# A change to a kernel

A Trainium2 kernel in raw Bass. Each change is traced through the code before it is run; then its result is given, and at the end why.

## The inputs

The reference program's inputs, by name, type and shape:

~~~text
x: float32 [16, 256, 2048]
ctx_4096: float32 [16, 256, 2048]
L0_xattn_Wq: float32 [512, 256]
L0_xattn_Wk: float32 [512, 256]
L0_xattn_Wv: float32 [512, 256]
L0_xattn_Wo: float32 [256, 512]
L0_xattn_bo: float32 [256]
L0_xattn_g: float32 [1, 256, 1]
L0_ffn_W_res: float32 [16, 2048]
L0_ffn_W_pre: float32 [4, 2048]
L0_ffn_W_post: float32 [4, 2048]
L0_ffn_H_res_base: float32 [4, 4]
L0_ffn_H_pre_base: float32 [4]
L0_ffn_H_post_base: float32 [4]
L0_ffn_gate: float32 [1]
L0_ffn_W_branch: float32 [512, 512]
~~~

## The kernel

This version passes the check below. Parts that the changes do not touch are left out, as marked.

~~~python
from contextlib import ExitStack
import concourse.bass as bass
from concourse import mybir
ALU = mybir.AluOpType
ACT = mybir.ActivationFunctionType
AX_X = mybir.AxisListType.X
F32 = mybir.dt.float32
F32R = mybir.dt.float32r
P = 128
BANK = 512
LN_EPS = 1e-5
NORM_FLOOR = 1e-12
STREAMS = 4
SINKHORN_ITERS = 50
SINKHORN_TAU = 0.1
RMS_EPS = 1.1920929e-07
DIM_HEAD = 64
REFRESH = 10
GROUPS = (4, 4, 4, 3, 1)
class Passed:
    def __init__(self, engine):
        self.engine, self.got = engine, {}
    def wait_ge(self, sem, value):
        if value > self.got.get(sem, 0):
            self.got[sem] = value
            self.engine.wait_ge(sem, value)
def xattn_ffn(nc, x, ctx, ctx_t, x_t, wq_t, wk_t, wv_t, wo_t, bo, g, w_maps_t, base, gate, w_branch, streams, coef_rows, bias_rows, out):
    NB, C, N = x.shape
    HID = wq_t.shape[1]
    CT = C // P
    NT = N // P
    DT = HID // P
    HEADS = HID // DIM_HEAD
    NQ = N // BANK
    PER = NT // NQ
    COLS = N // STREAMS
    KT = COLS // P
    MAPS = w_maps_t.shape[1]
    RES = STREAMS * STREAMS
    TMAX = max(GROUPS) * CT
    FIRST = [sum(GROUPS[:n]) for n in range(len(GROUPS))]
    GROUP_OF = [n for n, size in enumerate(GROUPS) for _ in range(size)]
    SCALE = DIM_HEAD ** -0.5
    PAIRS = NT // 2
    STEPS = NT + 9
    FG = DT * NQ + NT
    QB = 3
    TOK = 24
    PARTS = STREAMS + 1
    ONES = TOK * PARTS
    MIX_TILES = [[(FIRST[n] * C + at, min(TOK, size * C - at)) for at in range(0, size * C, TOK)]
                 for n, size in enumerate(GROUPS)]
    LOADS = 3
    def keys_of(b):
        return [(half, b, r, i) for r in range(DT) for half in "AB" for i in range(NQ)]
    def places_of(b):
        return keys_of(b) + [("Q", b, i) for i in range(STEPS)]
    order_of_places = [p for b in range(NB) for p in places_of(b)]
    place_ahead = dict(zip(order_of_places[1:], order_of_places))
    TAIL = ("T", NB)
    tasks = {}
    def put(place, *task):
        tasks.setdefault(place, []).append(task)
    for b in range(NB):
        keys = keys_of(b)
        if b:
            put(keys[0], "norm", b - 1)
            put(keys[3], "logits", b - 1)
        for i in range(NQ):
            put(keys[5 + i], "stat", b, i)
            put(keys[8 + 2 * i], "xmap", b, i)
        put(keys[9], "mean", b)
        for ct in range(CT):
            for i in range(NQ):
                put(keys[11 + 8 * ct + 2 * i], "center", b, ct, i)
        put(keys[12], "wq", b)
        if b + 1 < NB:
            put(keys[20], "load", b + 1)
        if b:
            put(keys[4], "pre", b - 1, 0)
            put(keys[5], "pre", b - 1, 1)
            put(keys[6], "pre", b - 1, 2)
            for ct in range(CT):
                for ph in range(6):
                    put(keys[8 + 9 * ct + ph + (ph > 2)], "y", b - 1, ct, ph)
    put(TAIL, "norm", NB - 1)
    put(TAIL, "logits", NB - 1)
    for ph in range(3):
        put(TAIL, "pre", NB - 1, ph)
    for ct in range(CT):
        for ph in range(6):
            put(TAIL, "y", NB - 1, ct, ph)
    SINK = 5 + 2 * (SINKHORN_ITERS - 1) + 2 * 5 + 3
    def spread(items, window):
        for n, task in enumerate(items):
            put(window[n * len(window) // len(items)], *task)
    starts = [order_of_places.index(keys_of(FIRST[gr] + GROUPS[gr])[4]) if gr + 1 < len(GROUPS) else len(order_of_places)
              for gr in range(len(GROUPS))]
    ends = [starts[gr] + (starts[gr + 1] - starts[gr]) * 3 // 5 for gr in range(len(GROUPS) - 1)]
    mix_number = 0
    mixes = []
    for gr in range(len(GROUPS)):
        mixes.append([("mix", mix_number + n) for n in range(len(MIX_TILES[gr]))])
        mix_number += len(MIX_TILES[gr])
    for gr in range(len(GROUPS) - 1):
        spread([("sink", gr)] * SINK, order_of_places[starts[gr]:ends[gr]])
        put(order_of_places[ends[gr]], "coefs", gr)
        last = ends[gr + 1] if gr + 2 < len(GROUPS) else len(order_of_places)
        some = order_of_places[ends[gr] + 3:last]
        spread(mixes[gr][:len(some)], some)
        left = mixes[gr][len(some):]
    for n in range(SINK):
        for task in left[n * len(left) // SINK:(n + 1) * len(left) // SINK]:
            put(TAIL, *task)
        put(TAIL, "sink", len(GROUPS) - 1)
    put(TAIL, "coefs", len(GROUPS) - 1)
    for task in mixes[-1]:
        put(TAIL, *task)
    TB = {}
    tb_at = {}
    SCALAR_READS, VECTOR_READS = {}, {}
    def use_tb(place, *name):
        TB[name] = len(TB)
        tb_at.setdefault(place, []).append(name)
        mine = SCALAR_READS if name[0] in ("fg", "pre", "y", "mix") else VECTOR_READS
        mine[name] = len(mine) + 1
    def use_tb_behind(place):
        for task in tasks.get(place, ()):
            if task[0] == "y" and task[3] == 3:
                use_tb(place, "pre", *task[1:3])
            elif task[0] == "y" and task[3] == 5:
                use_tb(place, "y", *task[1:3])
            elif task[0] == "mix":
                use_tb(place, "mix", task[1])
    for place in order_of_places:
        kind, b = place[0], place[1]
        if kind == "A":
            r, i = place[2:]
            if r >= 2 and i < 3:
                use_tb(place, "chain", b, r - 2, i)
            use_tb_behind(place)
            if r >= 1 and i >= 2:
                use_tb(place, "fg", b * FG + (r - 1) * NQ + i - 2)
        elif kind == "B":
            r, i = place[2:]
            if r >= 1 and i < 2:
                use_tb(place, "fg", b * FG + (r - 1) * NQ + i + 2)
            if r == DT - 1 and i >= 1:
                use_tb(place, "fg", b * FG + r * NQ + i - 1)
            use_tb_behind(place)
        else:
            i = place[2]
            if i < 3:
                use_tb(place, "chain", b, DT - 2, i)
            if 2 <= i < 5:
                use_tb(place, "chain", b, DT - 1, i - 2)
            if i == 0:
                use_tb(place, "fg", b * FG + DT * NQ - 1)
            if 4 <= i < NT + 4:
                use_tb(place, "fg", b * FG + DT * NQ + i - 4)
            use_tb_behind(place)
    use_tb_behind(TAIL)
    tb_names = list(TB)
    mix_tiles = [tile for tiles in MIX_TILES for tile in tiles]
    group_of_mix = [n for n, tiles in enumerate(MIX_TILES) for _ in tiles]
    stack = ExitStack()
    with stack:
        def sb(name, shape, dt=F32):
            return stack.enter_context(nc.sbuf_tensor(name, shape, dt))
        def sem(name):
            return stack.enter_context(nc.semaphore(name))
# ... lines 172 to 174 left out
        s_spill = [sem(f"s_spill{i}") for i in range(NQ)]
        s_mixld = [sem(f"s_mixld{i}") for i in range(LOADS)]
        s_coef = [sem(f"s_coef{i}") for i in range(2)]
        s_yst = [sem(f"s_yst{i}") for i in range(CT)]
# ... lines 179 to 253 left out
        y_sb = [sb(f"y_sb{i}", [P, COLS]) for i in range(CT)]
        mix_ld = [sb(f"mix_ld{i}", [P, COLS]) for i in range(LOADS)]
        mix_co = [sb(f"mix_co{i}", [P, STREAMS]) for i in range(LOADS)]
        mix_w = [sb(f"mix_w{i}", [P, TOK, STREAMS]) for i in range(LOADS)]
        mix_mask = sb("mix_mask", [P, TOK])
        mix_out = [sb(f"mix_out{i}", [P, COLS]) for i in range(2)]
        squares = sb("squares", [P, C], mybir.dt.bfloat16)
# ... lines 261 to 289 left out
        big_t = stack.enter_context(nc.psum_tensor("big", [P, 4, BANK], F32))
        big = [big_t[:, i, :] for i in range(4)]
        tb = [stack.enter_context(nc.psum_tensor(f"tb{i}", [P, BANK], F32)) for i in range(2)]
        kc_bank = stack.enter_context(nc.psum_tensor("kc_bank", [P, BANK], F32))
        misc = stack.enter_context(nc.psum_tensor("misc", [P, BANK], F32))
        x_maps = [misc[:, ct * MAPS:(ct + 1) * MAPS] for ct in range(CT)]
        on_maps = [misc[:, (CT + ct) * MAPS:(CT + ct + 1) * MAPS] for ct in range(CT)]
        def kl_count(b, dt, i):
            return (b * DT + dt) * NQ + i + 1
        def slot(b):
            return GROUP_OF[b] % 2 * TMAX + (b - FIRST[GROUP_OF[b]]) * CT
        def quarter(i):
            return slice(i * BANK, (i + 1) * BANK)
        def quarter_tiles(i):
            return slice(i * PER, (i + 1) * PER)
        def wait_read(w, n):
            name = tb_names[n]
            if name in SCALAR_READS:
                w.wait_ge(s_tba, SCALAR_READS[name])
            else:
                w.wait_ge(s_tbv, VECTOR_READS[name])
        SK_ACTS = 5 + 3 * -(-(SINKHORN_ITERS - 1) // REFRESH) + 1
        CONSTS = 11
        SK_STEPS = 3 + 1 + 4 + 1 + 3 + sum(
            6 * min(REFRESH, SINKHORN_ITERS - d) - 1 + 4 for d in range(1, SINKHORN_ITERS, REFRESH)) + 7 + 5
        def sync_program(e):
            w = Passed(e)
# ... lines 317 to 327 left out
            ]
            def load_ctx(b, i):
                if b:
                    w.wait_ge(s_ctx[i], b * 16)
                if b >= 2:
                    w.wait_ge(s_kl, kl_count(b - 2, DT - 1, NQ - 1))
                nc.sync.dma_start(ctx_sb[b % 2][:, :, quarter(i)],
                                  ctx[b].rearrange("(t p) n -> p t n", p=P)[:, :, quarter(i)]).then_inc(s_ctx[i], 16)
            def load_ctxt(b, i):
                if b:
                    w.wait_ge(s_use, (b - 1) * FG + (DT - 1) * NQ + i + 1)
                nc.sync.dma_start(ctxt[:, quarter_tiles(i), :],
                                  ctx_t[b].rearrange("(t p) c -> p t c", p=P)[:, quarter_tiles(i), :]).then_inc(s_ctxt[i], 16)
            def load_x_t(b, i):
                if b:
                    w.wait_ge(s_xm, (b - 1) * NQ + i + 1)
                nc.sync.dma_start(x_tr[:, quarter_tiles(i), :],
                                  x_t[b].rearrange("(t p) c -> p t c", p=P)[:, quarter_tiles(i), :]).then_inc(s_xt[i], 16)
            def load_x(b, i):
                if b:
                    w.wait_ge(s_x[i], b * 16)
                if b >= 2:
                    w.wait_ge(s_spill[i], (b - 1) * 16)
                    w.wait_ge(s_rst, (b - 2) * NQ + i + 1)
                    w.wait_ge(s_xp, (b - 1) * CT * 3)
                nc.sync.dma_start(x_sb[b % 2][:, :, quarter(i)],
                                  x[b].rearrange("(t p) n -> p t n", p=P)[:, :, quarter(i)]).then_inc(s_x[i], 16)
            def spill(b, i):
                w.wait_ge(s_res, (b * PAIRS + 2 * i + 2) * CT)
                nc.sync.dma_start(streams[b * C:(b + 1) * C, i, :].rearrange("(t p) n -> p t n", p=P),
                                  x_sb[b % 2][:, :, quarter(i)]).then_inc(s_spill[i], 16)
            def behind(place):
                for task in tasks.get(place, ()):
                    if task[0] == "load":
                        for i in range(NQ):
                            load_x(task[1], i)
                            load_x_t(task[1], i)
                            load_ctx(task[1], i)
                    elif task[0] == "y" and task[3] == 5:
                        b, ct = task[1:3]
                        w.wait_ge(s_tba, SCALAR_READS["y", b, ct])
                        nc.sync.dma_start(streams[b * C + ct * P:b * C + (ct + 1) * P, STREAMS, :], y_sb[ct][:]).then_inc(
                            s_yst[ct], 16)
                    elif task[0] == "coefs":
                        store_coefs(task[1])
                        for n, gr in enumerate(group_of_mix):
                            if gr == task[1] and mix_tiles[n][0] - FIRST[gr] * C < 2 * TOK:
                                load_mix(n)
                    elif task[0] == "mix":
                        n = task[1]
                        if n + 2 < len(mix_tiles) and group_of_mix[n + 2] == group_of_mix[n]:
                            load_mix(n + 2)
                        store_mix(n)
            def store_coefs(gr):
                tokens = slice(FIRST[gr] * C, (FIRST[gr] + GROUPS[gr]) * C)
                T = GROUPS[gr] * CT
                w.wait_ge(s_skd, (gr + 1) * SK_STEPS)
                if gr:
                    for i in range(2):
                        w.wait_ge(s_coef[i], gr * 16)
                nc.sync.dma_start(coef_rows[tokens].rearrange("(t p) s i -> p t s i", p=P), coef_all[:, 0:T]).then_inc(
                    s_coef[0], 16)
                nc.sync.dma_start(bias_rows[tokens].rearrange("(t p) i -> p t i", p=P), bias_all[:, 0:T]).then_inc(
                    s_coef[1], 16)
            def load_mix(n):
                first, count = mix_tiles[n]
                gr = group_of_mix[n]
                k = n % LOADS
                b = (first + count - 1) // C
                for i in range(NQ):
                    w.wait_ge(s_spill[i], (b + 1) * 16)
                for ct in range(CT):
                    w.wait_ge(s_yst[ct], (b + 1) * 16)
                for i in range(2):
                    w.wait_ge(s_coef[i], (gr + 1) * 16)
                if n >= LOADS:
                    w.wait_ge(s_tb, TB["mix", n - LOADS] + 1)
                else:
                    w.wait_ge(s_const, CONSTS)
                tokens = slice(first, first + count)
                nc.sync.dma_start(mix_ld[k][0:count * PARTS, :], streams[tokens].rearrange("c s n -> (c s) n")).then_inc(
                    s_mixld[k], 16)
                nc.sync.dma_start(mix_co[k][0:count * PARTS, :], coef_rows[tokens].rearrange("c s i -> (c s) i")).then_inc(
                    s_mixld[k], 16)
                nc.sync.dma_start(mix_w[k][ONES:ONES + 1, 0:count, :], bias_rows[tokens].rearrange("(a c) i -> a c i", a=1)
                                  ).then_inc(s_mixld[k], 16)
            def store_mix(n):
                first, count = mix_tiles[n]
                w.wait_ge(s_tba, SCALAR_READS["mix", n])
                nc.sync.dma_start(out[first:first + count].rearrange("c i n -> (c i) n"),
                                  mix_out[n % 2][0:count * STREAMS, :]).then_inc(s_out[n % 2], 16)
            first = 7
            for i in [first, *[k for k in range(len(small)) if k != first]]:
                if i == first:
                    load_ctx(0, 0)
                d, s = small[i]
                nc.sync.dma_start(d, s).then_inc(s_small[i], 16)
                if i == first:
# ... lines 426 to 431 left out
            for b in range(NB):
                for place in keys_of(b):
                    behind(place)
                for i in range(STEPS):
# ... lines 436 to 439 left out
                    behind(("Q", b, i))
            behind(TAIL)
            for i in range(2):
                w.wait_ge(s_out[i], (len(mix_tiles) + 1 - i) // 2 * 16)
            for i in range(NQ):
                w.wait_ge(s_spill[i], NB * 16)
        def tensor_program(e):
            w = Passed(e)
            def take_tb(*name):
                n = TB[name]
                if n >= 2:
                    wait_read(w, n - 2)
                return tb[n % 2]
            def key_logits(b, dt, i):
                if dt:
                    w.wait_ge(s_kexp, kl_count(b, dt - 1, i))
                else:
                    w.wait_ge(s_small[7], 16)
                    w.wait_ge(s_ctx[i], (b + 1) * 16)
                    if b and i < 2:
                        w.wait_ge(s_qsub, (b - 1) * NT + NT - 1 + i)
                    elif b:
                        w.wait_ge(s_scl, ((b - 1) * PAIRS + PAIRS - 3 + i) * 2)
                for ct in range(CT):
# ... lines 464 to 466 left out
            def key_transpose(b, dt, i):
                n = b * FG + dt * NQ + i
                bank = take_tb("fg", n)
                w.wait_ge(s_kexp, kl_count(b, dt, i))
                w.wait_ge(s_const, 2)
                for j in range(PER):
                    at = (i * PER + j) * P
                    t = nc.tensor.transpose(bank[:, j * P:(j + 1) * P], k_exp[:, at:at + P], ident[:])
                t.then_inc(s_tb, 1)
            def key_context(b, dt, i):
                n = b * FG + dt * NQ + i
                if i == 0 and dt:
                    w.wait_ge(s_kcr, b * DT + dt)
                elif i == 0 and b:
                    w.wait_ge(s_res, b * PAIRS * 2)
                if dt == 0:
# ... lines 483 to 489 left out
            def chain(b, dt, k):
                n = b * DT + dt
                bank = take_tb("chain", b, dt, k)
                if k == 0:
                    w.wait_ge(s_kcr, n + 1)
                    for j in range(CT):
                        t = nc.tensor.transpose(bank[:, j * P:(j + 1) * P], chain_raw[:, j * P:(j + 1) * P], ident[:])
                elif k == 1:
                    w.wait_ge(s_small[5], 16)
                    w.wait_ge(s_tbv, VECTOR_READS["chain", b, dt, 0])
                    for ct in range(CT):
                        t = nc.tensor.matmul(bank[:, 0:P], wv[:, ct, dt * P:(dt + 1) * P], chain_t[:, ct * P:(ct + 1) * P],
                                             start=ct == 0, stop=ct == CT - 1)
                else:
                    w.wait_ge(s_small[6], 16)
                    w.wait_ge(s_tbv, VECTOR_READS["chain", b, dt, 1])
                    t = nc.tensor.matmul(bank[:, 0:C], chain_m[:], wo[:, dt, :], start=True, stop=True)
                t.then_inc(s_tb, 1)
            def query_logits(b, i):
                n = b * NT + i
                if i >= 2:
                    w.wait_ge(s_qsub, n - 1)
                else:
                    w.wait_ge(s_kexp, kl_count(b, DT - 1, i))
                w.wait_ge(s_cent, (b + 1) * CT * NQ)
                w.wait_ge(s_wq, (b + 1) * CT)
                for ct in range(CT):
                    t = nc.tensor.matmul(big[i % 2], x_sb[b % 2][:, ct, i * P:(i + 1) * P], wqs[:, ct, :], start=ct == 0,
                                         stop=ct == CT - 1)
                t.then_inc(s_ql, 1)
            def query_transpose(b, i):
                n = b * FG + DT * NQ + i
                p = b * PAIRS + i // 2
                bank = take_tb("fg", n)
                w.wait_ge(s_qn, p + 1)
                for j in range(DT):
                    t = nc.tensor.transpose(bank[:, j * P:(j + 1) * P], q_sb[p % QB][:, i % 2, j * P:(j + 1) * P], ident[:])
                t.then_inc(s_tb, 1)
            def attention_out(b, i):
# ... lines 529 to 531 left out
                if i % 2 == 0:
                    if p < 2:
                        w.wait_ge(s_kexp, kl_count(b, DT - 1, 2 + p))
                    else:
                        w.wait_ge(s_scl, (b * PAIRS + p - 1) * 2)
                w.wait_ge(s_tba, SCALAR_READS["fg", n])
# ... lines 538 to 542 left out
            def return_pair(b, p):
                n = b * PAIRS + p
                if p:
                    w.wait_ge(s_res, n * 2)
                else:
                    w.wait_ge(s_kcr, (b + 1) * DT)
                w.wait_ge(s_scl, (n + 1) * 2)
                for ct in range(CT):
                    for j in range(2):
                        at = ct * 2 * P + j * P
                        nc.tensor.transpose(kc_bank[:, at:at + P], on[j][:, ct * P:(ct + 1) * P], ident[:])
                for j in range(2):
                    for ct in range(CT):
# ... lines 556 to 558 left out
            def maps_of_x(b, q):
                w.wait_ge(s_xt[q], (b + 1) * 16)
                if q == 0:
                    w.wait_ge(s_small[4], 16)
                    w.wait_ge(s_lg, b)
                    w.wait_ge(s_ready, 6)
                for j in range(PER):
                    for ct in range(CT):
                        t = nc.tensor.matmul(x_maps[ct], x_tr[:, q * PER + j, ct * P:(ct + 1) * P], wmap[:, q * PER + j, :],
                                             start=q == 0 and j == 0 and ct == 0, stop=False)
                t.then_inc(s_xm, 1)
            def behind(place):
                for task in tasks.get(place, ()):
                    if task[0] == "xmap":
                        maps_of_x(*task[1:])
                    elif task[0] == "y" and task[3] == 3:
                        b, ct = task[1:3]
                        bank = take_tb("pre", b, ct)
# ... lines 577 to 579 left out
                        t.then_inc(s_tb, 1)
                    elif task[0] == "y" and task[3] == 5:
                        b, ct = task[1:3]
                        bank = take_tb("y", b, ct)
# ... lines 584 to 588 left out
                        t.then_inc(s_tb, 1)
                    elif task[0] == "mix":
                        n = task[1]
                        k = n % LOADS
                        count = mix_tiles[n][1]
                        bank = take_tb("mix", n)
                        w.wait_ge(s_mixld[k], (n // LOADS + 1) * 48)
                        w.wait_ge(s_blk, n + 1)
                        weights = mix_w[k][0:ONES + 1, 0:count, :].rearrange("p c i -> p (c i)")
                        t = nc.tensor.matmul(bank[0:count * STREAMS, :], weights, mix_ld[k][0:ONES + 1, :], start=True, stop=True)
                        t.then_inc(s_tb, 1)
            w.wait_ge(s_const, 6)
# ... lines 601 to 604 left out
            for b in range(NB):
                for r in range(DT):
                    for i in range(NQ):
                        if r or not b:
                            key_logits(b, r, i)
                        if r >= 2 and i < 3:
# ... lines 611 to 623 left out
                for i in range(STEPS):
# ... lines 625 to 640 left out
                    if b + 1 < NB and i in (16, 17, 21, 23):
                        key_logits(b + 1, 0, (16, 17, 21, 23).index(i))
                    if 4 <= i < NT + 4:
                        query_transpose(b, i - 4)
                    behind(("Q", b, i))
            behind(TAIL)
        def vector_program(e):
            w = Passed(e)
# ... lines 649 to 662 left out
            def read_banks(place):
                for name in tb_at.get(place, ()):
                    if name[0] == "chain":
                        chain_bank(*name[1:])
            def chain_bank(b, dt, k):
# ... lines 668 to 671 left out
                if k == 0:
                    nc.vector.tensor_copy(chain_t[:], bank[:, 0:C]).then_inc(s_tbv, 1)
                elif k == 1:
                    w.wait_ge(s_const, 5)
                    nc.vector.tensor_tensor(chain_m[:], bank[:, 0:P], head_mask[:], ALU.mult).then_inc(s_tbv, 1)
                else:
                    if b:
                        w.wait_ge(s_use, b * FG)
                    nc.vector.tensor_tensor(merged[:, dt, :], bank[:, 0:C], bo_heads[:], ALU.add).then_inc(s_tbv, 1)
            def key_max(b, dt, i):
                w.wait_ge(s_kl, kl_count(b, dt, i))
                nc.vector.tensor_reduce(kmax[:, 1 + i:2 + i], big[i], AX_X, ALU.max).then_inc(s_kmax, 1)
            def key_max_all(b, dt):
                w.wait_ge(s_kmax, kl_count(b, dt, NQ - 1))
                n = b * DT + dt
                if n:
                    w.wait_ge(s_kexp, n * NQ)
                nc.vector.tensor_reduce(kmax[:, 0:1], kmax[:, 1:1 + NQ], AX_X, ALU.max, negate=True).then_inc(s_kneg, 1)
            def key_sum(b, dt):
                n = b * DT + dt
                w.wait_ge(s_kexp, kl_count(b, dt, NQ - 1))
                nc.vector.tensor_reduce(ksum[:, NQ:NQ + 1], ksum[:, 0:NQ], AX_X, ALU.add).then_inc(s_ksum, 1)
                w.wait_ge(s_ksum, 2 * n + 1)
                nc.vector.reciprocal(ksum[:, NQ + 1:NQ + 2], ksum[:, NQ:NQ + 1]).then_inc(s_ksum, 1)
            def context_out(b, dt):
                n = b * DT + dt
                w.wait_ge(s_use, b * FG + dt * NQ + NQ)
                w.wait_ge(s_ksum, 2 * n + 2)
                if n:
                    w.wait_ge(s_tb, TB["chain", (n - 1) // DT, (n - 1) % DT, 0] + 1)
                nc.vector.tensor_scalar(chain_raw[:], kc_bank[:, 0:C], ksum[:, NQ + 1:NQ + 2], None,
                                        ALU.mult).then_inc(s_kcr, 1)
            def quarter_stats(target, b, i):
                for ct in range(CT):
                    t = nc.vector.bn_stats(target[:, ct, i, :], x_sb[b % 2][:, ct, quarter(i)])
                return t
            def row_stats(target, source):
                for ct in range(CT):
                    t = nc.vector.bn_aggr(target[:, ct, :], source[:, ct, :, :].rearrange("p a b -> p (a b)"))
                return t
            def first_stats(b, i):
                w.wait_ge(s_x[i], (b + 1) * 16)
                quarter_stats(stats1, b, i).then_inc(s_st, 1)
            def first_mean(b):
                w.wait_ge(s_st, 7 * b + 4)
                row_stats(mv1, stats1).then_inc(s_st, 1)
                w.wait_ge(s_st, 7 * b + 5)
                if b:
                    w.wait_ge(s_n2, 6 * b)
                    w.wait_ge(s_cent, b * CT * NQ)
                    w.wait_ge(s_r1, b)
                nc.vector.tensor_scalar(neg_m1[:], mv1[:, :, 0], -1.0, None, ALU.mult).then_inc(s_st, 1)
                nc.vector.tensor_scalar(var1[:], mv1[:, :, 1], LN_EPS, None, ALU.add).then_inc(s_st, 1)
# ... lines 725 to 764 left out
            def query_max(b, i):
                w.wait_ge(s_ql, b * NT + i + 1)
                nc.vector.tensor_reduce(qmax[:, i % 2, :], big[i % 2].rearrange(heads, d=DIM_HEAD), AX_X,
                                        ALU.max).then_inc(s_qmax, 1)
            def query_subtract(b, i):
                n = b * NT + i
                p = b * PAIRS + i // 2
                w.wait_ge(s_qmax, n + 1)
                if p >= QB:
                    last = (p - QB) * 2 + 1
                    w.wait_ge(s_tb, TB["fg", last // NT * FG + DT * NQ + last % NT] + 1)
                nc.vector.tensor_tensor(q_sb[p % QB][:, i % 2, :].rearrange(heads, d=DIM_HEAD),
                                        big[i % 2].rearrange(heads, d=DIM_HEAD),
                                        qmax[:, i % 2, :].unsqueeze(2).broadcast_to([P, HEADS, DIM_HEAD]),
                                        ALU.subtract).then_inc(s_qsub, 1)
            def query_sum(b, p):
                n = b * PAIRS + p
                w.wait_ge(s_half, n + 1)
                nc.vector.tensor_reduce(qsum[:, p % 2, 0, :], qhalf[:], AX_X, ALU.add).then_inc(s_qsum, 1)
                w.wait_ge(s_qsum, 2 * n + 1)
                if n >= 2:
                    w.wait_ge(s_qn, n - 1)
                nc.vector.reciprocal(qsum[:, p % 2, 1, :], qsum[:, p % 2, 0, :]).then_inc(s_qsum, 1)
            def floor_pair(b, p):
                n = b * PAIRS + p
                w.wait_ge(s_sq, 2 * n + 2)
                if n >= 2:
                    w.wait_ge(s_rnorm, n - 1)
                nc.vector.tensor_scalar(nrm[:, p % 2, 1, :], nrm[:, p % 2, 0, :], NORM_FLOOR * NORM_FLOOR, None,
                                        ALU.max).then_inc(s_floor, 1)
# ... lines 795 to 809 left out
            def step(instruction):
                instruction.then_inc(s_skd, 1)
                skd[0] += 1
                w.wait_ge(s_skd, skd[0])
            def sinkhorn(gr):
                T = GROUPS[gr] * CT
# ... lines 816 to 822 left out
                def over_j(v):
                    return v.unsqueeze(2).broadcast_to([P, T, STREAMS, STREAMS])
                def over_i(v):
                    return v.unsqueeze(3).broadcast_to([P, T, STREAMS, STREAMS])
                def by_column(m):
                    return m.rearrange("p t i j -> p t j i")
                def over_streams(v):
                    return v.unsqueeze(2).broadcast_to([P, T, STREAMS])
                w.wait_ge(s_lg, first + GROUPS[gr])
                if gr:
                    for i in range(2):
# ... lines 834 to 860 left out
                while done < SINKHORN_ITERS:
                    w.wait_ge(s_ska, acts)
                    rounds = min(REFRESH, SINKHORN_ITERS - done)
                    for r in range(rounds):
                        if r:
                            step(nc.vector.tensor_tensor(skw, skp, over_j(skb), ALU.mult))
                        step(nc.vector.tensor_reduce(skr, skw if r else skp, AX_X, ALU.add))
                        step(nc.vector.reciprocal(ska, skr))
                        yield
# ... lines 870 to 884 left out
                flat = skp.rearrange("p t i j -> p t (i j)")
                mixed = coef_all[:, 0:T, 0:STREAMS, :]
                kept = coef_all[:, 0:T].rearrange("p t s i -> p t (s i)")[:, :, 0:RES:STREAMS + 1]
                post = coef_all[:, 0:T, STREAMS, :]
# ... lines 889 to 891 left out
                step(nc.vector.tensor_reduce(skr, skp, AX_X, ALU.add))
                step(nc.vector.tensor_tensor(mixed, skp.rearrange("p t i j -> p t j i"),
                                             r2_all[:, tiles].unsqueeze(2).unsqueeze(3).broadcast_to([P, T, STREAMS, STREAMS]),
                                             ALU.mult))
                step(nc.vector.tensor_scalar(kept, kept, 1.0, None, ALU.add))
                step(nc.vector.tensor_tensor(skr, skr, over_streams(nmur_all[:, tiles]), ALU.mult))
                step(nc.vector.tensor_tensor(bias, skr, over_streams(m1_all[:, tiles]), ALU.add))
                yield
                cols = slice(RES + STREAMS, RES + 2 * STREAMS)
# ... lines 901 to 907 left out
                yield
            def pre_weights(b, ph):
                tiles = slice(b * CT, (b + 1) * CT)
                source = lg[:, slot(b):slot(b) + CT, RES:RES + STREAMS]
                def wide(v):
                    return v.unsqueeze(2).broadcast_to([P, CT, STREAMS])
                if ph == 0:
                    w.wait_ge(s_lg, b + 1)
                    if b:
# ... lines 917 to 920 left out
                    nc.vector.tensor_tensor(pre[:], source, wide(pre_s[:, :, 0]), ALU.subtract).then_inc(s_prd, 1)
                elif ph == 1:
                    w.wait_ge(s_pre, b + 1)
                    nc.vector.tensor_reduce(pre_s[:, :, 0], pre[:], AX_X, ALU.add).then_inc(s_prd, 1)
                    w.wait_ge(s_prd, 6 * b + 3)
                    nc.vector.reciprocal(pre_s[:, :, 1], pre_s[:, :, 0]).then_inc(s_prd, 1)
                else:
                    w.wait_ge(s_prd, 6 * b + 4)
                    nc.vector.tensor_tensor(pre[:], pre[:], wide(pre_s[:, :, 1]), ALU.mult).then_inc(s_prd, 1)
                    w.wait_ge(s_prd, 6 * b + 5)
                    nc.vector.tensor_tensor(pre[:], pre[:], wide(r2_all[:, tiles]), ALU.mult).then_inc(s_prd, 1)
            running = {}
            def add_stream(b, ct, j):
                n = b * CT + ct
                w.wait_ge(s_xpa, n + 1)
                w.wait_ge(s_xp, n * 3 + j - 1)
                nc.vector.scalar_tensor_tensor(
                    out=x_pre[:], in0=x_sb[b % 2][:, ct, quarter(j)], scalar=pre[:, ct, j:j + 1], in1=x_pre[:],
                    op0=ALU.mult, op1=ALU.add).then_inc(s_xp, 1)
            def behind(place):
                for task in tasks.get(place, ()):
                    if task[0] == "norm":
                        norm_rows(task[1])
                    elif task[0] == "logits":
                        logits(task[1])
                    elif task[0] == "stat":
                        first_stats(*task[1:])
                    elif task[0] == "mean":
                        first_mean(task[1])
                    elif task[0] == "sink":
                        gr = task[1]
                        if gr not in running:
                            running[gr] = sinkhorn(gr)
                        next(running[gr], None)
                    elif task[0] == "pre":
                        pre_weights(*task[1:])
                    elif task[0] == "y" and task[3] == 1:
                        add_stream(task[1], task[2], 1)
                    elif task[0] == "y" and task[3] == 2:
                        add_stream(task[1], task[2], 2)
                        add_stream(task[1], task[2], 3)
            for b in range(NB):
                for r in range(DT):
                    for i in range(NQ):
                        place = ("A", b, r, i)
                        if i and (r or not b):
                            key_max(b, r, i - 1)
                        read_banks(place_ahead.get(place))
                        behind(place)
                    if r or not b:
                        key_max(b, r, NQ - 1)
                        key_max_all(b, r)
# ... lines 973 to 979 left out
                for i in range(STEPS):
# ... lines 981 to 994 left out
                    if b + 1 < NB and i in (17, 18, 22, 24):
                        key_max(b + 1, 0, (17, 18, 22, 24).index(i))
                    behind(place)
                if b + 1 < NB:
                    key_max_all(b + 1, 0)
            read_banks(order_of_places[-1])
            behind(TAIL)
        def scalar_program(e):
            w = Passed(e)
            def key_exp(b, dt, i):
                n = b * DT + dt
                w.wait_ge(s_kneg, n + 1)
                if n:
                    w.wait_ge(s_tb, TB["fg", b * FG + dt * NQ - NQ + i if dt else (b - 1) * FG + (DT - 1) * NQ + i] + 1)
                    w.wait_ge(s_ksum, 2 * n)
                nc.scalar.activation(k_exp[:, i * BANK:(i + 1) * BANK], big[i], ACT.Exp, bias=kmax[:, 0:1],
                                     accum_out=ksum[:, i:i + 1]).then_inc(s_kexp, 1)
            def turn(k):
                n = TB["fg", k]
                w.wait_ge(s_tb, n + 1)
                if k >= 3:
                    w.wait_ge(s_use, k - 2)
                nc.scalar.copy(turned[k % 3][:], tb[n % 2][:]).then_inc(s_tba, 1)
            def query_exp(b, p):
                n = b * PAIRS + p
                w.wait_ge(s_qsub, 2 * n + 2)
                nc.scalar.activation(q_sb[n % QB][:], q_sb[n % QB][:], ACT.Exp).then_inc(s_qexp, 1)
            def square_pair(b, p):
                n = b * PAIRS + p
                k = p % 2
                w.wait_ge(s_use, b * FG + DT * NQ + 2 * p + 2)
                if n >= 2:
                    w.wait_ge(s_floor, n - 1)
                for j in range(2):
                    if n or j:
                        w.wait_ge(s_sq, 2 * n + j)
                    nc.scalar.activation(squares[:], big[2 + k][:, j * C:(j + 1) * C], ACT.Square,
                                         accum_out=nrm[:, k, 0, j:j + 1]).then_inc(s_sq, 1)
            def scale_pair(b, p):
                n = b * PAIRS + p
                k = p % 2
                w.wait_ge(s_rnorm, n + 1)
                if n:
                    w.wait_ge(s_ret, n)
                for j in range(2):
                    nc.scalar.activation(on[j][:], big[2 + k][:, j * C:(j + 1) * C], ACT.Copy,
                                         scale=nrm[:, k, 2, j:j + 1]).then_inc(s_scl, 1)
            def center(b, ct, i):
                w.wait_ge(s_st, 7 * b + 6)
                rows = x_sb[b % 2][:, ct, quarter(i)]
                nc.scalar.activation(rows, rows, ACT.Identity, bias=neg_m1[:, ct:ct + 1]).then_inc(s_cent, 1)
            def start_pre(b, ct):
                n = b * CT + ct
                w.wait_ge(s_prd, 6 * b + 6)
                if n:
                    w.wait_ge(s_tb, TB["pre", (n - 1) // CT, (n - 1) % CT] + 1)
                nc.scalar.activation(x_pre[:], x_sb[b % 2][:, ct, quarter(0)], ACT.Identity, bias=nmur_all[:, n:n + 1],
                                     scale=pre[:, ct, 0:1]).then_inc(s_xpa, 1)
            def pre_out(b, ct):
                n = TB["pre", b, ct]
                w.wait_ge(s_tb, n + 1)
                nc.scalar.copy(pre_t[:], tb[n % 2][:]).then_inc(s_tba, 1)
            def y_out(b, ct):
                n = TB["y", b, ct]
                w.wait_ge(s_tb, n + 1)
                if b:
                    w.wait_ge(s_yst[ct], b * 16)
                nc.scalar.copy(y_sb[ct][:], tb[n % 2][:]).then_inc(s_tba, 1)
            def mix_bank(n):
                m = TB["mix", n]
                rows = mix_tiles[n][1] * STREAMS
                w.wait_ge(s_tb, m + 1)
                if n >= 2:
                    w.wait_ge(s_out[n % 2], n // 2 * 16)
                nc.scalar.copy(mix_out[n % 2][0:rows, :], tb[m % 2][0:rows, :]).then_inc(s_tba, 1)
            def sinkhorn(gr):
                T = GROUPS[gr] * CT
                skp, skw, ska, skb, skr = (a[:, 0:T] for a in (skp_all, skw_all, ska_all, skb_all, skr_all))
                post = coef_all[:, 0:T, STREAMS, :]
                def function(target, source, func, count):
                    w.wait_ge(s_skd, count)
                    nc.scalar.activation(target, source, func).then_inc(s_ska, 1)
                d = gr * SK_STEPS + 3
# ... lines 1078 to 1091 left out
                done = 1
                while done < SINKHORN_ITERS:
                    rounds = min(REFRESH, SINKHORN_ITERS - done)
                    done += rounds
                    d += 6 * rounds - 1
# ... lines 1097 to 1112 left out
            def behind(place):
                for task in tasks.get(place, ()):
                    if task[0] == "sink":
                        gr = task[1]
                        if gr not in running:
                            running[gr] = sinkhorn(gr)
                        next(running[gr], None)
                    elif task[0] == "pre" and task[2] == 0:
                        b = task[1]
                        w.wait_ge(s_prd, 6 * b + 2)
                        nc.scalar.activation(pre[:], pre[:], ACT.Exp).then_inc(s_pre, 1)
                    elif task[0] == "y" and task[3] == 0:
                        start_pre(*task[1:3])
                    elif task[0] == "y" and task[3] == 3:
                        pre_out(*task[1:3])
                    elif task[0] == "y" and task[3] == 5:
                        y_out(*task[1:3])
                    elif task[0] == "mix":
                        mix_bank(task[1])
                    elif task[0] == "center":
                        center(*task[1:])
            w.wait_ge(s_small[3], 16)
            nc.scalar.activation(gates[:, 1:2], gates[:, 0:1], ACT.Exp, scale=-1.0).then_inc(s_sig, 1)
            for b in range(NB):
# ... lines 1137 to 1148 left out
                for i in range(STEPS):
# ... lines 1150 to 1159 left out
                    behind(("Q", b, i))
            behind(TAIL)
        def pool_program(e):
            w = Passed(e)
# ... lines 1164 to 1178 left out
            nc.gpsimd.affine_select(out=mix_mask[:], in_=mix_mask[:], compare_op=ALU.is_ge, fill=0.0, base=0,
                                    pattern=[[-PARTS, TOK]], channel_multiplier=1).then_inc(s_const, 1)
            w.wait_ge(s_const, 9)
            nc.gpsimd.affine_select(out=mix_mask[:], in_=mix_mask[:], compare_op=ALU.is_ge, fill=0.0, base=PARTS - 1,
                                    pattern=[[PARTS, TOK]], channel_multiplier=-1).then_inc(s_const, 1)
            for k in range(LOADS):
                w.wait_ge(s_const, 10)
                last = nc.gpsimd.memset(mix_ld[k][:], 1.0)
            last.then_inc(s_const, 1)
            w.wait_ge(s_const, 11)
            def scale_wq(b):
                w.wait_ge(s_r1, b + 1)
                w.wait_ge(s_small[8], 16)
                if b:
                    w.wait_ge(s_ql, b * NT)
                for ct in range(CT):
                    nc.gpsimd.tensor_scalar(wqs[:, ct, :], wq[:, ct, :], r1[:, ct:ct + 1], None, ALU.mult).then_inc(s_wq, 1)
            def mix_matrix(n):
                k = n % LOADS
                w.wait_ge(s_mixld[k], (n // LOADS + 1) * 48)
                nc.gpsimd.tensor_tensor(mix_w[k][0:ONES, :, :], mix_mask[0:ONES, :].unsqueeze(2).broadcast_to([ONES, TOK, STREAMS]),
                                        mix_co[k][0:ONES, :].unsqueeze(1).broadcast_to([ONES, TOK, STREAMS]),
                                        ALU.mult).then_inc(s_blk, 1)
            def query_half(b, p):
                n = b * PAIRS + p
                exps = q_sb[n % QB].rearrange("p t (h d) -> p (t h) d", d=DIM_HEAD)
                w.wait_ge(s_qexp, n + 1)
                if n:
                    w.wait_ge(s_qsum, 2 * n - 1)
                nc.gpsimd.tensor_tensor(qhalf[:], exps[:, :, 0:DIM_HEAD // 2], exps[:, :, DIM_HEAD // 2:DIM_HEAD],
                                        ALU.add).then_inc(s_half, 1)
            def query_normalise(b, p):
                n = b * PAIRS + p
                exps = q_sb[n % QB].rearrange("p t (h d) -> p (t h) d", d=DIM_HEAD)
                w.wait_ge(s_qsum, 2 * n + 2)
                w.wait_ge(s_half, n + 1)
                nc.gpsimd.tensor_tensor(exps, exps,
                                        qsum[:, p % 2, 1, :].unsqueeze(2).broadcast_to([P, 2 * HEADS, DIM_HEAD]),
                                        ALU.mult).then_inc(s_qn, 1)
            def reciprocal_norm(b, p):
                n = b * PAIRS + p
                k = p % 2
                w.wait_ge(s_floor, n + 1)
                if n >= 2:
                    w.wait_ge(s_scl, 2 * (n - 1))
                nc.gpsimd.tensor_tensor(nrm[:, k, 2, :], nrm[:, k, 1, :], half_power[:], ALU.pow).then_inc(s_rnorm, 1)
            def behind(place):
                for task in tasks.get(place, ()):
                    b = task[1]
                    if task[0] == "norm":
                        w.wait_ge(s_n2, 6 * b + 3)
                        nc.gpsimd.tensor_tensor(r2_all[:, b * CT:(b + 1) * CT], var2[:, 0, :], half_power[:],
                                                ALU.pow).then_inc(s_r2, 1)
                        if b:
                            w.wait_ge(s_lg, b)
                        nc.gpsimd.tensor_tensor(rr[:], var2[:, 1, :], half_power[:], ALU.pow).then_inc(s_r2, 1)
                    elif task[0] == "mean":
                        w.wait_ge(s_st, 7 * b + 7)
                        nc.gpsimd.tensor_tensor(r1[:], var1[:], half_power[:], ALU.pow).then_inc(s_r1, 1)
                    elif task[0] == "mix":
                        n = task[1]
                        if n == 0 or group_of_mix[n - 1] != group_of_mix[n]:
                            mix_matrix(n)
                        if n + 1 < len(mix_tiles) and group_of_mix[n + 1] == group_of_mix[n]:
                            mix_matrix(n + 1)
                    elif task[0] == "wq":
                        scale_wq(b)
            for b in range(NB):
                for place in keys_of(b):
                    behind(place)
                for i in range(STEPS):
                    if i >= 8 and i % 2 == 0 and i < NT + 8:
                        reciprocal_norm(b, (i - 8) // 2)
                    if i >= 3 and i % 2 and i < NT + 3:
                        query_normalise(b, (i - 3) // 2)
                    if i >= 2 and i % 2 == 0 and i < NT + 2:
                        query_half(b, (i - 2) // 2)
                    behind(("Q", b, i))
            behind(TAIL)
        nc.scalar.preload_act_table_set("natural_log_exp_and_others")
        block = stack.enter_context(nc.Block())
        @block.sync
        def _(e):
            sync_program(e)
        @block.tensor
        def _(e):
            tensor_program(e)
        @block.vector
        def _(e):
            vector_program(e)
        @block.scalar
        def _(e):
            scalar_program(e)
        @block.gpsimd
        def _(e):
            pool_program(e)
def kernel(x, ctx_4096, L0_xattn_Wq, L0_xattn_Wk, L0_xattn_Wv, L0_xattn_Wo, L0_xattn_bo, L0_xattn_g, L0_ffn_W_res,
           L0_ffn_W_pre, L0_ffn_W_post, L0_ffn_H_res_base, L0_ffn_H_pre_base, L0_ffn_H_post_base, L0_ffn_gate,
           L0_ffn_W_branch):
    import numpy as np
    import concourse.bacc as bacc
    from concourse.bass_utils import run_bass_kernel_spmd
    host = {
        "x": x,
        "ctx": ctx_4096,
        "ctx_t": np.swapaxes(ctx_4096, 1, 2),
        "x_t": np.swapaxes(x, 1, 2),
        "wq_t": np.transpose(L0_xattn_Wq),
        "wk_t": np.transpose(L0_xattn_Wk),
        "wv_t": np.transpose(L0_xattn_Wv),
# ... lines 1289 to 1298 left out
    for name, a in host.items():
        a = np.ascontiguousarray(a)
        arrays[f"in_{name}"] = a
        aps.append(nc.dram_tensor(f"in_{name}", a.shape, mybir.dt.from_np(a.dtype), kind="ExternalInput").ap())
    shape = tuple(x.shape)
    tokens, cols = shape[0] * shape[1], shape[2] // STREAMS
    for name, dims in (("streams", (tokens, STREAMS + 1, cols)), ("coef_rows", (tokens, STREAMS + 1, STREAMS)),
                       ("bias_rows", (tokens, STREAMS))):
        aps.append(nc.dram_tensor(name, dims, F32, kind="Internal").ap())
    out = nc.dram_tensor("out_0", shape, F32, kind="ExternalOutput").ap()
    aps.append(out.rearrange("b c (i n) -> (b c) i n", i=STREAMS))
    xattn_ffn(nc, *aps)
    r = run_bass_kernel_spmd(nc, [arrays], core_ids=[0])
    return r.results[0]["out_0"]
~~~

## The check

Each version is built for the chip and then run in the instruction-level simulator with its race detector on. The run must end, and the outputs must be finite and agree with the reference within bounds. A version can fail by a data race, a semaphore race, a deadlock, NaN or inf, wrong values, a read of memory that it has not written, or a refusal by the build. The simulator fills memory that was never written with NaN and refuses most reads of bytes that still belong to an earlier tile.

## Change 1, to the kernel above

~~~diff
--- before.py
+++ after.py
@@ -16,7 +16,7 @@
 RMS_EPS = 1.1920929e-07
 DIM_HEAD = 64
 REFRESH = 10
-GROUPS = (4, 4, 4, 3, 1)
+GROUPS = (4, 4, 4, 2, 2)
 class Passed:
     def __init__(self, engine):
         self.engine, self.got = engine, {}
@@ -50,7 +50,7 @@
     ONES = TOK * PARTS
     MIX_TILES = [[(FIRST[n] * C + at, min(TOK, size * C - at)) for at in range(0, size * C, TOK)]
                  for n, size in enumerate(GROUPS)]
-    LOADS = 3
+    LOADS, AHEAD = 6, 4
     def keys_of(b):
         return [(half, b, r, i) for r in range(DT) for half in "AB" for i in range(NQ)]
     def places_of(b):
@@ -67,7 +67,7 @@
             put(keys[0], "norm", b - 1)
             put(keys[3], "logits", b - 1)
         for i in range(NQ):
-            put(keys[5 + i], "stat", b, i)
+            put(keys[4 + i], "stat", b, i)
             put(keys[8 + 2 * i], "xmap", b, i)
         put(keys[9], "mean", b)
         for ct in range(CT):
@@ -75,14 +75,14 @@
                 put(keys[11 + 8 * ct + 2 * i], "center", b, ct, i)
         put(keys[12], "wq", b)
         if b + 1 < NB:
-            put(keys[20], "load", b + 1)
+            put(keys[25], "load", b + 1)
         if b:
             put(keys[4], "pre", b - 1, 0)
             put(keys[5], "pre", b - 1, 1)
             put(keys[6], "pre", b - 1, 2)
             for ct in range(CT):
                 for ph in range(6):
-                    put(keys[8 + 9 * ct + ph + (ph > 2)], "y", b - 1, ct, ph)
+                    put(keys[((10, 12, 13, 14, 15, 16), (18, 20, 21, 22, 23, 24))[ct][ph]], "y", b - 1, ct, ph)
     put(TAIL, "norm", NB - 1)
     put(TAIL, "logits", NB - 1)
     for ph in range(3):
@@ -91,30 +91,36 @@
         for ph in range(6):
             put(TAIL, "y", NB - 1, ct, ph)
     SINK = 5 + 2 * (SINKHORN_ITERS - 1) + 2 * 5 + 3
-    def spread(items, window):
-        for n, task in enumerate(items):
-            put(window[n * len(window) // len(items)], *task)
-    starts = [order_of_places.index(keys_of(FIRST[gr] + GROUPS[gr])[4]) if gr + 1 < len(GROUPS) else len(order_of_places)
-              for gr in range(len(GROUPS))]
-    ends = [starts[gr] + (starts[gr + 1] - starts[gr]) * 3 // 5 for gr in range(len(GROUPS) - 1)]
-    mix_number = 0
-    mixes = []
+    LAST = len(GROUPS) - 1
+    PACE = 6
+    starts = [order_of_places.index(keys_of(FIRST[gr] + GROUPS[gr])[4]) for gr in range(LAST)] + [len(order_of_places)]
+    mixes, mix_number, ready = [], 0, []
     for gr in range(len(GROUPS)):
         mixes.append([("mix", mix_number + n) for n in range(len(MIX_TILES[gr]))])
         mix_number += len(MIX_TILES[gr])
-    for gr in range(len(GROUPS) - 1):
-        spread([("sink", gr)] * SINK, order_of_places[starts[gr]:ends[gr]])
-        put(order_of_places[ends[gr]], "coefs", gr)
-        last = ends[gr + 1] if gr + 2 < len(GROUPS) else len(order_of_places)
-        some = order_of_places[ends[gr] + 3:last]
-        spread(mixes[gr][:len(some)], some)
-        left = mixes[gr][len(some):]
+    for gr in range(LAST):
+        free = [place for place in order_of_places[starts[gr]:starts[gr + 1] - 8] if place[0] != "A"]
+        free = free[:SINK * 8 // 7]
+        for n in range(SINK):
+            put(free[n * len(free) // SINK], "sink", gr)
+        end = order_of_places.index(free[-1])
+        put(order_of_places[end + 1], "coefs", gr)
+        ready.append((end + 6, mixes[gr]))
+    waiting, since = [], 0
+    for at, place in enumerate(order_of_places):
+        while ready and ready[0][0] <= at:
+            waiting += ready.pop(0)[1]
+        since += 1
+        if waiting and since >= PACE:
+            put(place, *waiting.pop(0))
+            since = 0
+    waiting += [task for _, tiles in ready for task in tiles]
     for n in range(SINK):
-        for task in left[n * len(left) // SINK:(n + 1) * len(left) // SINK]:
+        for task in waiting[n * len(waiting) // SINK:(n + 1) * len(waiting) // SINK]:
             put(TAIL, *task)
-        put(TAIL, "sink", len(GROUPS) - 1)
-    put(TAIL, "coefs", len(GROUPS) - 1)
-    for task in mixes[-1]:
+        put(TAIL, "sink", LAST)
+    put(TAIL, "coefs", LAST)
+    for task in mixes[LAST]:
         put(TAIL, *task)
     TB = {}
     tb_at = {}
@@ -371,12 +377,12 @@
                     elif task[0] == "coefs":
                         store_coefs(task[1])
                         for n, gr in enumerate(group_of_mix):
-                            if gr == task[1] and mix_tiles[n][0] - FIRST[gr] * C < 2 * TOK:
+                            if gr == task[1] and mix_tiles[n][0] - FIRST[gr] * C < AHEAD * TOK:
                                 load_mix(n)
                     elif task[0] == "mix":
                         n = task[1]
-                        if n + 2 < len(mix_tiles) and group_of_mix[n + 2] == group_of_mix[n]:
-                            load_mix(n + 2)
+                        if n + AHEAD < len(mix_tiles) and group_of_mix[n + AHEAD] == group_of_mix[n]:
+                            load_mix(n + AHEAD)
                         store_mix(n)
             def store_coefs(gr):
                 tokens = slice(FIRST[gr] * C, (FIRST[gr] + GROUPS[gr]) * C)
~~~

### Trace

1. Hunks in order.
 - `GROUPS` goes from (4, 4, 4, 3, 1) to (4, 4, 4, 2, 2). This alters FIRST, GROUP_OF, MIX_TILES, `slot(b)` and the sinkhorn widths.
 - `LOADS, AHEAD = 6, 4`: six each of `mix_ld`, `mix_co`, `mix_w` and `s_mixld`.
 - "stat" moves from keys[5 + i] to keys[4 + i], "load" from keys[20] to keys[25], and the "y" phases move to an explicit list.
 - The placement of "sink", "coefs" and "mix" is rewritten, with `PACE = 6`.
 - `sync_program` prefetches four tiles at "coefs" and tile n + AHEAD at "mix".

2. Sizes. The groups sum to 16, so NB = 16. The bank uses suggest C = 256, N = 2048 and HID = 512, so CT = 2, NQ = 4, NT = 16 and DT = 4. A batch has 32 key places and STEPS = 25 query places, 57 in all, and 912 over the run. Key index is r*8 + i, plus 4 for half "B". The mix tiles number 43, 43, 43, 22, 22: group 1 starts at tile 43, group 2 at 86, group 3 at 129.

3. New slots: are the bytes written before being read? `for k in range(LOADS)` memsets all six `mix_ld` to 1.0, and `load_mix` for n < 6 waits `CONSTS`, which follows the last memset. The Trainium skill says each Q7 core takes its share of successive instructions in order, so the last memset's completion covers the earlier ones. `mix_w` rows 0:120 come from `mix_matrix`, row 120 from the bias DMA, and `mix_co` from its DMA. The first use of every slot is a full tile of 24 tokens, so a later 8-token tile meets only old finite rows under a zero mask. Closed.

4. Slot reuse: can load n overwrite a live tile? `w.wait_ge(s_tb, TB["mix", n - LOADS] + 1)` holds it until the matmul of n - 6, which itself waited `s_blk` and all 48 of `s_mixld[k]`. Each semaphore therefore carries one tile's three DMAs at a time. Data is safe; what remains is whether that wait can always be met.

5. Moved "load" and "y". `load_x(b + 1)` waits `s_xp` ≥ b * CT * 3, every add_stream of batch b - 1, the last of which is now at keys[21] or [22]. "load" at keys[25] stands behind both that and the y store at keys[24] in sync order. "stat" at keys[4..7] still precedes "mean" at keys[9], so `s_st` ≥ 7b + 4 keeps its meaning. The y banks now fall at keys[16] and [24], which are "A" places; `use_tb_behind` ranks them after a chain there. The tensor lines for that order are left out and are not judged. The tensors' own bytes in SBUF grow by 3 * (2048 + 16 + 384) = 7344 per partition; the total cannot be formed.

6. Sink windows. SINK = 5 + 98 + 10 + 3 = 116, and `SINK * 8 // 7` = 132. There are 41 non-"A" places per batch.
 - gr 0: start 4*57 + 4 = 232. Batches 4, 5 and 6 give 123 free places, and nine more reach batch 7, key 20: end = 399 + 20 = 419. "coefs" is at 420, ready at 425.
 - gr 1: everything 228 later: end 647, "coefs" 648, ready 653.
 - gr 2: starts[2] = 12*57 + 4 = 688, but starts[3] = 14*57 + 4 = 802 since group 3 now has two batches. The slice ends at 793. Batch 12 gives 41 and batch 13 gives 16 + 21 = 37, so 78 places, under 132. The last one is place 793 (a query place): "coefs" 794, ready 799.

7. Mix placement. `if waiting and since >= PACE` emits one tile per six places. Tile 0 goes at 425, tile n at 425 + 6n while the list is not empty. Tile 42 lands at 677, after group 1 joined at 653, so the list never empties there and tile 43 follows at 683. A group needs 43 * 6 = 258 places against a spacing of 228, so the mixes lag.

8. "coefs" 1 at place 648. Tiles with 425 + 6n ≤ 648 are 0 to 37. Sync then runs `load_mix` for 43 to 46, waiting on mixes 37 to 40. Does it hang? Loads up to 37 + 4 = 41 are already issued, and the stores of tiles 36 and 37 too. `mix_bank(38)` needs store 36, `mix_bank(39)` needs store 37, and matmul 40 needs neither a later store nor a later load of tiles. From the printed lines the sync queue can resume after matmul 40. The tile chain shows no failure here, with little slack.

9. "coefs" 2 at place 794. Tiles with 425 + 6n ≤ 794 are 0 to 61 (tile 61 is at 791). On sync, `mix_tiles[n][0] - FIRST[gr] * C < AHEAD * TOK` selects tiles 86 to 89. `load_mix(86)` waits `s_tb` ≥ TB["mix", 80] + 1, the matmul of tile 80. Issued so far are loads up to 61 + 4 = 65 and stores up to 61. Sync is one in-order program, so nothing behind this wait is issued: load 66 and store 62 both belong to "mix" 62, at place 797.

10. Can the other engines reach matmul 80 without sync? `mix_bank(64)` waits `s_out[0]` ≥ 64 // 2 * 16 = 512. Stores of even tiles 0 to 60 are 31, giving 496. Store 62 is behind the sync wait, so the scalar queue stops there at the latest. Independently, matmul 66 waits `s_mixld[0]` ≥ (66 // 6 + 1) * 48 = 576, and only loads 0 to 60 of slot 0 have been issued, 11 * 48 = 528. Tensor cannot pass that wait, and tile 80 lies after tile 66 in its order. So sync waits for tensor, and tensor and scalar wait for sync.

11. Might `Passed` drop the wait, or `s_tb` be already high? `got` drops a wait only after an equal or larger one has been passed, and the printed sync waits on `s_tb` are mix tiles in rising order. `s_tb` counts banks in TB order, and tile 80's bank comes after tile 66's. The earlier waits of `load_mix(86)` name batch 8 spills and y stores, which are long done, and the two coefficient stores that `store_coefs` issued just before, which can complete. The wait stands.

12. Do earlier groups mask it? The first tiles of group 0 wait only `s_const`. The group 1 crossing was followed in step 8. `lg` parity is also fine: group 4's first logits go at keys_of(15)[3] = 858, past gr 2's last sink at 793.

13. Weighing. Slot reuse and new buffers are ordered, and no data fault was found ahead of the hang. The cycle at "coefs" 2 follows from program order and counts alone, so it holds on every schedule: sync at `load_mix(86)` needs matmul 80, which needs tiles that sync loads later. The forecast is a deadlock.

Verdict before the run: it deadlocks (chance of passing: 3 in 100).

### Result

The version deadlocked.

~~~text
DeadlockException: Deadlock detected!
simulate(): machine quiescent with 46 timeline(s) still parked — deadlock:
  core 0 I-10302: parked on SemWait { wait: SyncWait { sync_type: semaphore, id: 153, ant_name: Some("s_tba"), wait_mode: sem_ge_imm, wait_value: Some(566), wait_reg: None }, receive_overhead_ns: 29 }
  core 0 I-1233: parked on SemWait { wait: SyncWait { sync_type: semaphore, id: 152, ant_name: Some("s_tb"), wait_mode: sem_ge_imm, wait_value: Some(844), wait_reg: None }, receive_overhead_ns: 0 }
  core 0 I-18667: parked on SemWait { wait: SyncWait { sync_type: semaphore, id: 155, ant_name: Some("s_use"), wait_mode: sem_ge_imm, wait_value: Some(452), wait_reg: None }, receive_overhead_ns: 11 }
[cut]
~~~

## Trying a fix

Steps 9 and 10 found this fault. The parked s_tb wait for 844 is likely load_mix(86) in sync; the s_tba wait for 566 and the s_use wait for 452, in batch 14, are likely its followers. The message is cut and names no engine.

~~~diff
--- before.py
+++ after.py
@@ -377,11 +377,10 @@
                     elif task[0] == "coefs":
                         store_coefs(task[1])
-                        for n, gr in enumerate(group_of_mix):
-                            if gr == task[1] and mix_tiles[n][0] - FIRST[gr] * C < AHEAD * TOK:
-                                load_mix(n)
+                        stored.append(task[1])
+                        load_ahead()
                     elif task[0] == "mix":
                         n = task[1]
-                        if n + AHEAD < len(mix_tiles) and group_of_mix[n + AHEAD] == group_of_mix[n]:
-                            load_mix(n + AHEAD)
+                        mixed.append(n)
+                        load_ahead()
                         store_mix(n)
             def store_coefs(gr):
@@ -418,4 +417,10 @@
                 nc.sync.dma_start(mix_w[k][ONES:ONES + 1, 0:count, :], bias_rows[tokens].rearrange("(a c) i -> a c i", a=1)
                                   ).then_inc(s_mixld[k], 16)
+            stored, mixed, loaded = [], [], []
+            def load_ahead():
+                while (len(loaded) < min(len(mixed) + AHEAD, len(mix_tiles))
+                       and group_of_mix[len(loaded)] < len(stored)):
+                    load_mix(len(loaded))
+                    loaded.append(len(loaded))
             def store_mix(n):
                 first, count = mix_tiles[n]
~~~

Loads now go out in tile order, at most AHEAD past the mixes passed and only for stored groups. Load n + 4 waits for matmul n - 2, already behind its place, so "coefs" 2 and 3 cannot block sync. Each load still precedes its own mix, across group ends too. Buffers and semaphores stay as they are. The risk is an untested fault beyond batch 14, in TAIL or the two-batch last groups; none was found in the printed lines. Chance of passing: 90 in 100.

The patched version passed the check.

The pass confirms that burst loading closed the cycle, and that SBUF, TAIL and the last two groups hold; it was not run on a chip. The patch cures the fault and gives up only the burst of four loads at a "coefs" while older mixes lag. "coefs" 3, at place 904, had the same slip and is mended by the same hunks. The forecast's "already behind its place" means that matmul n - 2 belongs to an earlier place or, in TAIL, to an earlier task. No hunk was tested alone.

## Why change 1 failed

A queue stopped at a wait issues nothing behind it. So a load's slot-release wait may name only a matmul that tensor can reach with the loads and stores that already stand earlier in sync's program. The stores count where a copy that must come before that matmul waits for them. The rule comes from the code: `sync_program` is one in-order program. A chip would hang too (not run).

The earlier kernel spread each group's mixes before the next "coefs", so its loads waited on tiles already issued.

The trace in hindsight. Steps 9 and 10 decided it, and the message's counts agree with the sizes that step 2 suggested. With those sizes the printed `use_tb` lines give `TB["mix", 80]` = 843, so `load_mix(86)` waits for exactly the reported 844.

Step 5, "the last of which is now at keys[21] or [22]", is loose: ph 2 of ct 1 is at keys[21]. Step 3 names only an 8-token short tile; a four-batch group ends in one of 16 tokens (1024 - 42*24), which the same argument covers. Step 12, "wait only `s_const`", is false as written: `load_mix` also waits `s_spill`, `s_yst` and `s_coef` for those tiles, and only the slot-release wait is `s_const`. Step 11's "in rising order" is false: loads 43 to 46 go out at "coefs" 1 and load 42 only at "mix" 38, so its wait on mix 36 follows the wait on mix 40. The largest tile waited on before `load_mix(86)` is still 59, so the wait on 80 stands. None of these touches the verdict.

The failing run also settles step 8: places past the "coefs" 1 crossing were reached. Tensor likely stopped at a bank reuse behind mix 64, before the matmul 66 wait that step 10 also named; that wait could not have been met either. The tensor order in step 5 and the SBUF total rested on left-out lines or sizes, and the patched version, which keeps both, passed.

To carry over. When prefetch of a new group is issued in one burst at a program point on an in-order queue, check that each load's slot-release wait names a matmul that the other engines can reach with the loads and stores already earlier on that queue, especially where tile pacing lags the groups. Loads 43 to 46 at "coefs" 1 met this even though the stores of tiles 38 to 40 came later.
